# A change to a kernel

A Trainium2 kernel in raw Bass. Each change is traced through the code before it is run; then its result is given, and at the end why.

## The inputs

From the reference program:

~~~python
kernel_name = 'mk_decoder_preln_d1_seqx_r8_6d1da4'
~~~

The reference program's inputs, by name, type and shape:

~~~text
x: float32 [4, 512, 128]
ctx_1024: float32 [4, 77, 128]
mask_BxS2_ik0: int32 [4, 77]
L0_attn_Wq: float32 [128, 128]
L0_attn_bq: float32 [128]
L0_attn_Wk: float32 [128, 128]
L0_attn_bk: float32 [128]
L0_attn_Wv: float32 [128, 128]
L0_attn_bv: float32 [128]
L0_attn_Wo: float32 [128, 128]
L0_attn_bo: float32 [128]
L0_xattn_Wq: float32 [128, 128]
L0_xattn_bq: float32 [128]
L0_xattn_Wk: float32 [128, 128]
L0_xattn_bk: float32 [128]
L0_xattn_Wv: float32 [128, 128]
L0_xattn_bv: float32 [128]
L0_ffn_gate_weight: float32 [8, 128]
L0_ffn_w_gate: float32 [8, 64, 128]
L0_ffn_w_up: float32 [8, 64, 128]
L0_ffn_w_down: float32 [8, 128, 64]
L0_ffn_ws_gate: float32 [128, 128]
L0_ffn_ws_up: float32 [128, 128]
L0_ffn_ws_down: float32 [128, 128]
~~~

## The kernel

This version passes the check below. Parts that the changes do not touch are left out, as marked.

~~~python
from contextlib import ExitStack
import concourse.bass as bass
from concourse import mybir
ALU = mybir.AluOpType
ACT = mybir.ActivationFunctionType
AX_X = mybir.AxisListType.X
F32 = mybir.dt.float32
BF16 = mybir.dt.bfloat16
I32 = mybir.dt.int32
U32 = mybir.dt.uint32
P = 128
B = 4
N = 512
NT = N // P
H = 16
DK = P // H
NK = 77
E = 8
# ... lines 19 to 25 left out
EPS = 1e-5
ROUTE = 2.5
FAR = -1e30
MAX_TILES = [(qt, g, k) for qt, k in enumerate((4, 2, 1, 1)) for g in range(0, 4, k)]
NM = len(MAX_TILES)
XMAX_TILES = [(qt, h, n) for qt in range(NT) for h, n in ((0, 6), (6, 5), (11, 5))]
PIECES = ([[(g, 0, 0)] for g in range(4)]
# ... lines 33 to 35 left out
GROUPS = [(half, e) for half in range(2) for e in range(2)]
NG = len(GROUPS)
SLOTS = 3 * NG
STEPS = 4
HEAD = SLOTS // 3
TPG = len(PIECES)
TILES = TPG * NG
# ... lines 43 to 49 left out
def on_pool(t):
    return t % TPG not in ON_DVE
def applied_before(t, pool):
    return sum(on_pool(x) == pool for x in range(t))
# ... lines 54 to 57 left out
def set_tiles(s):
    return range(TPG * (s // 3) + SETS[s % 3][0], TPG * (s // 3) + SETS[s % 3][1])
def kind_of(t):
    return 0 if t % TPG < 4 else 1 if t % TPG < 8 else 2
def s_tiles(i, j):
    tiles = set_tiles(i)
    return tiles[j:j + 1] if i % 3 < 2 else tiles if j == 0 else ()
def maxima(i, j):
    if 5 <= i < 8:
        return GROUP_3.get((i, j), ())
    if i % 3 < 2:
        n = AHEAD + 5 * (i % 3) + j
        return tuple(range(n, min(n + 1 + (i % 3 == 0 and j == 3), NM)))
    return (j,)
def max_group(s, i):
    grp = i // 3 + 1 + (i % 3 == 2)
    return s + grp // NG, grp % NG
def max_stage(i, s):
    return not (s == B - 1 and i >= SLOTS - 4)
def run_slots(slot):
    for s in range(B):
        for i in range(SLOTS):
            slot(i, s=s, c=s - 1 if s else None, e=s - 2 if s > 1 and i < HEAD else None)
    for i in range(SLOTS):
        slot(i, c=B - 1, e=B - 2 if i < HEAD else None)
    for i in range(HEAD):
        slot(i, e=B - 1)
class Ring:
    def __init__(self, banks, ready, free):
        self.banks, self.ready, self.free, self.uses = banks, ready, free, {}
# ... lines 88 to 92 left out
    def freed(self, key):
        return self.free[self.uses[key] % len(self.banks)]
    def written(self, key):
        return self.uses[key] + 1
    def emptied(self, key):
        return self.uses[key] // len(self.banks) + 1
def decoder_layer(nc, x, ctx_in, mask, w, bias_cols, bias_rows, wgu, wd, gate, squares, decay, sel, iota,
# ... lines 100 to 103 left out
    with ctx:
        def sb(name, shape, dt=F32):
            return ctx.enter_context(nc.sbuf_tensor(name, shape, dt))
# ... lines 107 to 111 left out
        mask_scr = nc.dram_tensor("mask_scr", (NPART, B * NK), BF16, kind="Internal").ap()
        kx_scr = nc.dram_tensor("kx_scr", (NPART, P, B * NK), BF16, kind="Internal").ap()
# ... lines 114 to 116 left out
        bo2 = sb("bo2", [P, P])
        wgu_sb = sb("wgu_sb", [P, 2, FC * P])
        wd_sb = sb("wd_sb", [P, FC, P])
        gate_sb = sb("gate_sb", [P, E])
        id_f = sb("id_f", [P, P])
        id_b = sb("id_b", [P, P], BF16)
        diag_b = sb("diag_b", [P, 4, P], BF16)
# ... lines 124 to 130 stand in the diff
        mask_b = sb("mask_b", [B, NPART, NK], BF16)
        xin = [sb(f"xin{i}", [P, NT, P]) for i in range(2)]
# ... lines 133 to 139 stand in the diff
        xnT = sb("xnT", [P, N])
        qk_r = sb("qk_r", [P, 2, N])
        q_part = sb("q_part", [P, NPART, N], BF16)
        k_part = sb("k_part", [P, NPART, N], BF16)
        Qs = sb("Qs", [P, H, N], BF16)
        Ks = sb("Ks", [P, H, N], BF16)
        Vs = [sb(f"Vs{i}", [P, NT, H, 32]) for i in range(2)]
        mx = sb("mx", [P, NT, 4])
        mx_r = sb("mx_r", [P, NT, 4])
        mx_part = sb("mx_part", [P, NT, P // 4, 4], BF16)
        mxT = sb("mxT", [NPART * 4, N], BF16)
        Ps = sb("Ps", [P, TPG, N])
        Nh = sb("Nh", [P, 2, N])
        den = sb("den", [P, NT * 4, 2])
        at = sb("at", [P, NT, P])
        atT = sb("atT", [P, N])
        x1 = sb("x1", [P, NT, P])
        Kx_all = sb("Kx_all", [P, H * B * NK + P], BF16)
        Kx = Kx_all[:, 0:H * B * NK].rearrange("p (h t) -> p h t", h=H)
# ... lines 159 to 165 stand in the diff
        qx_part = sb("qx_part", [P, NPART, N], BF16)
        Qx = sb("Qx", [P, H, N], BF16)
        mxx = sb("mxx", [P, NT, H])
        mxx_r = sb("mxx_r", [P, NT, H])
        mxx_part = sb("mxx_part", [P, NT, P // H, H], BF16)
        mxxT = sb("mxxT", [NPART * H, N], BF16)
        Px = sb("Px", [P, 8, N])
        cin = Px[0:NK, 0, :].rearrange("p (b d) -> p b d", d=P)
        cT = Px[:, 1, 0:B * NK]
        kx_r = Px[:, 2, 0:B * NK]
        kx_part = Px[:, 3, 0:NPART * B * NK // 2].bitcast(BF16).rearrange("p (i t) -> p i t", i=NPART)
# ... lines 177 to 183 left out
        x2 = sb("x2", [P, NT, P])
# ... lines 185 to 193 left out
        comb_f = sb("comb_f", [P, NT, E])
        comb_r = sb("comb_r", [P, NT, E])
        comb_part = sb("comb_part", [P, NT, P // E, E], BF16)
# ... lines 197 to 202 left out
        yo = x2
        bank = [ctx.enter_context(nc.psum_tensor(f"bank{i}", [P, N], F32)) for i in range(8)]
# ... lines 205 to 234 left out
        s_ln = sem("s_ln")
        s_rstd = sem("s_rstd")
# ... lines 237 to 240 left out
        mx_split = sem("mx_split")
        exp_done = sem("exp_done")
        dec_pool = sem("dec_pool")
# ... lines 244 to 246 left out
        m_ready, m_free = sem("m_ready"), [sem("m_free0"), sem("m_free1")]
        sc_ready, sc_free = sem("sc_ready"), [sem("sc_free0"), sem("sc_free1")]
        sa_ready, sa_free = sem("sa_ready"), [sem("sa_free0")]
        x_ln = sem("x_ln")
        x_rstd = sem("x_rstd")
# ... lines 252 to 254 left out
        xmx_split = sem("xmx_split")
        xpv_done = sem("xpv_done")
        x_norm = sem("x_norm")
        g_step = sem("g_step")
# ... lines 259 to 261 left out
        sc = Ring(bank[0:2], sc_ready, sc_free)
        m = Ring(bank[2:4], m_ready, m_free)
        sa = Ring(bank[4:5], sa_ready, sa_free)
        cb = Ring(bank[5:7], c_ready, c_free)
# ... lines 266 to 268 left out
        def _(pe):
# ... lines 270 to 275 left out
            def turn(ps, src):
                for t in range(NT):
                    last = pe.transpose(ps[:, P * t:P * t + P], src(t), id_f[:, :])
                return last
            def s_front(b):
                pe.wait_ge(s_xn, b + 1)
                ps = use(m, ("xnT", b))
                turn(ps, lambda t: xn[:, t, :]).then_inc(m_ready, 1)
            def s_project(b):
                pe.wait_ge(m.freed(("xnT", b)), m.emptied(("xnT", b)))
                for name, i in (("q", WQ), ("k", WK)):
                    ps = use(m, (name, b))
                    mm(ps[:, :], w_sb[:, i, :], xnT[:, :]).then_inc(m_ready, 1)
            def s_values_in(b):
# ... lines 290 to 292 left out
                last.then_inc(m_ready, 1)
            def s_max(b, grp, n):
                half, e = GROUPS[grp]
                qt, g0, k = MAX_TILES[n]
                wd_ = P * (qt + 1)
                if n == 0 and b == 0 and half == 0:
                    pe.wait_ge(group_in[grp], 128)
                elif n == 0:
                    pe.wait_ge(stack_in[half], 128 * (b + half))
                ps = use(m, ("max", b, grp, n))
# ... lines 303 to 308 left out
                ins.then_inc(m_ready, 1)
            def s_max_turn(b, grp):
                pe.wait_ge(mx_split, 4 * (NG * b + grp) + 4)
                ps = use(m, ("turn", b, grp))
                for t in range(NT):
                    ins = pe.transpose(ps[:, P // 2 * t:P // 2 * (t + 1)].bitcast(BF16),
                                       mx_part[:, t].rearrange("p i h -> p (i h)"), id_b[:, :])
                ins.then_inc(m_ready, 1)
            def s_scores(b, t):
                half, e = GROUPS[t // TPG]
                if t % TPG == 0:
                    pe.wait_ge(max_row, 16 * (NG * b + t // TPG + 1))
                ps = use(sc, (b, t))
                for g, kt, c in PIECES[t % TPG]:
# ... lines 323 to 325 left out
            def s_values(b, s):
                half, e = GROUPS[s // 3]
                if s % 6 == 0:
                    pe.wait_ge(m.freed(("v", b)), m.emptied(("v", b)))
                    use(sa, (b, half))
                ps = sa.bank((b, half))
                done = TILES * b + TPG * (s // 3) + SETS[s % 3][1]
                pe.wait_ge(dec_pool, applied_before(done, True))
                pe.wait_ge(dec_dve, applied_before(done, False))
                pieces = [(i, *piece) for i in range(*SETS[s % 3]) for piece in PIECES[i]]
                for i, g, kt, c in sorted(pieces, key=lambda p: (p[2], p[1])):
                    h = head(half, e, g)
                    last = mm(ps[32 * g:32 * g + 32, P * kt:N], Vs[b % 2][:, kt, h, :], Ps[:, i, c:c + N - P * kt],
                              start=(e == 0 and kt == 0), stop=(e == 1 and kt == 2))
                last.then_inc(pv_done, 1)
            def s_tail(b, half):
                pe.wait_ge(sa_free[0], sa.emptied((b, half)))
                ps = use(cb, ("tail", b, half))
                turn(ps, lambda t: Nh[:, half, P * t:P * t + P]).then_inc(c_ready, 1)
            def s_at(b):
                pe.wait_ge(cb.freed(("tail", b, 1)), cb.emptied(("tail", b, 1)))
                ps = use(cb, ("at", b))
                turn(ps, lambda t: at[:, t, :]).then_inc(c_ready, 1)
            def s_out_proj(b):
                pe.wait_ge(cb.freed(("at", b)), cb.emptied(("at", b)))
# ... lines 351 to 359 left out
            def context():
                pe.wait_ge(ctx_in_s, 16)
                ps = use(cb, "ctx")
                for b in range(B):
                    last = pe.transpose(ps[:, NK * b:NK * b + NK], cin[:, b, :], id_f[0:NK, 0:NK])
                last.then_inc(c_ready, 1)
            def context_keys():
                pe.wait_ge(cb.freed("ctx"), cb.emptied("ctx"))
                ps = use(cb, "kx")
                mm(ps[:, 0:B * NK], w_sb[:, WXK, :], cT[:, :]).then_inc(c_ready, 1)
            def context_values():
                ps = use(cb, "vx")
                for b in range(B):
                    last = mm(ps[0:NK, P * b:P * b + P], cT[:, NK * b:NK * b + NK], w_sb[:, WXV, :])
                last.then_inc(c_ready, 1)
            def c_norm(b):
                pe.wait_ge(x_xn, 2 * b + 1)
                ps = use(cb, ("xn2T", b))
                turn(ps, lambda t: xn2[:, t, :]).then_inc(c_ready, 1)
            def c_queries(b):
                pe.wait_ge(cb.freed(("xn2T", b)), cb.emptied(("xn2T", b)))
                ps = use(cb, ("xq", b))
                mm(ps[:, :], w_sb[:, WXQ, :], xn2T[:, :]).then_inc(c_ready, 1)
            def c_max(b, n):
# ... lines 384 to 388 left out
                qt, h0, k = XMAX_TILES[n]
                ps = use(cb, ("xmax", b, n))
# ... lines 391 to 394 left out
            def c_max_turn(b):
                pe.wait_ge(xmx_split, 4 * b + 4)
                ps = use(cb, ("xturn", b))
                for t in range(NT):
                    ins = pe.transpose(ps[:, P // 2 * t:P // 2 * (t + 1)].bitcast(BF16),
                                       mxx_part[:, t].rearrange("p i h -> p (i h)"), id_b[:, :])
                ins.then_inc(c_ready, 1)
            def c_score(b, t):
# ... lines 403 to 406 left out
                at_ = (B * h + b) * NK
                mm(ps[:, :], Kx_all[:, at_:at_ + P], Qx[:, h, :]).then_inc(c_ready, 1)
            def c_values(b, v):
                if v == 0 and b == 0:
                    pe.wait_ge(cb.freed("vx"), cb.emptied("vx"))
                for t in range(4 * v, 4 * v + 4):
                    pe.wait_ge(cb.freed(("xs", b, t)), cb.emptied(("xs", b, t)))
# ... lines 414 to 420 left out
            def c_tail(b, half):
                pe.wait_ge(xa_free[0], xa.emptied((b, half)))
                ps = use(cb, ("xtail", b, half))
                turn(ps, lambda t: Nx[:, half, P * t:P * t + P]).then_inc(c_ready, 1)
            def experts_in(b):
# ... lines 426 to 430 left out
                turn(ps, lambda t: xe[:, t, :]).then_inc(c_ready, 1)
            def logits(b):
                pe.wait_ge(cb.freed(("xeT", b)), cb.emptied(("xeT", b)))
# ... lines 434 to 441 left out
            def weights(b):
                pe.wait_ge(g_step, 13 * b + 13)
                ps = use(cb, ("comb", b))
                for t in range(NT):
                    ins = pe.transpose(ps[:, P // 2 * t:P // 2 * (t + 1)].bitcast(BF16),
                                       comb_part[:, t].rearrange("p i e -> p (i e)"), id_b[:, :])
                ins.then_inc(c_ready, 1)
            def expert_weight(b, c):
                if c == 0:
                    pe.wait_ge(cb.freed(("comb", b)), cb.emptied(("comb", b)))
                ps = use(cb, ("wt", b, c))
                mm(ps[:, :], sel_b[:, c, :], combT[:, :]).then_inc(c_ready, 1)
            def expert_out(b, c):
                key = ("wt", b, c) if c < FC - 1 else ("up", b, c)
                pe.wait_ge(cb.freed(key), cb.emptied(key))
# ... lines 457 to 464 left out
            def slot(i, s=None, c=None, e=None):
                for j in range(STEPS):
                    at_ = (i, j)
                    if s is not None:
                        for t in s_tiles(i, j):
# ... lines 470 to 474 left out
                        if at_ == (10, 3) and s < B - 1:
# ... lines 476 to 478 left out
                        if s < B - 1:
# ... lines 480 to 496 left out
                    if c is not None:
# ... lines 498 to 521 left out
                    if e is not None:
# ... lines 523 to 555 left out
            for n in range(NM):
# ... lines 557 to 564 left out
        def _(sp):
# ... lines 566 to 582 left out
            def first_stacks(grp):
                sp.wait_ge(scr_out, 32)
                hs = heads(*GROUPS[grp])
                for s in range(NPART):
                    sp.dma_start(*stack_cols(Qs, q_scr, DK * NPART * s, 0, DK * NPART, hs)).then_inc(group_in[grp], 16)
                for row, at_, n in key_rows():
                    sp.dma_start(*stack_cols(Ks, k_scr, row, at_, n, hs)).then_inc(group_in[grp], 16)
            def stacks_in(b, half):
                if b:
                    sp.wait_ge(sc_ready, sc.written((b - 1, TILES // 2 * (half + 1) - 1)))
# ... lines 593 to 597 left out
            def s_max_rows(b, grp):
                key = ("turn", b, grp)
                sp.wait_ge(m.freed(key), m.emptied(key))
                sp.dma_start(Qs[KM:P, heads(*GROUPS[grp]), :], mxT[:, :]).then_inc(max_row, 16)
            def load_x(b):
# ... lines 603 to 605 left out
                sp.dma_start(xin[b % 2][:, :, :], x_v[b]).then_inc(x_in[b % 2], 16)
            def x_keys():
# ... lines 608 to 616 left out
                for i in range(NPART):
                    sp.dma_start(Kx[KX + i:KX + i + 1, :, :],
                                 mask_scr[i:i + 1].unsqueeze(1).broadcast_to([1, H, B * NK])).then_inc(mask_rows, 16)
# ... lines 620 to 627 left out
            def c_max_rows(b):
                key = ("xturn", b)
                sp.wait_ge(cb.freed(key), cb.emptied(key))
                sp.dma_start(Qx[KM:P, :, :], mxxT[:, :]).then_inc(xmax_row, 16)
            def store_y(b):
                sp.wait_ge(xa_free[0], xa.emptied(("y", b)))
                sp.dma_start(out_v[b], yo[:, :, :]).then_inc(y_out, 16)
            def slot(i, s=None, c=None, e=None):
                if s is not None:
                    if s < B - 1 and i == 6:
                        parts_out(s + 1)
                    if i == 2 and 1 <= s < B - 1:
# ... lines 640 to 642 left out
                if c is not None:
                    if i == 3:
                        x_queries(c)
                if s is not None and s < B - 1 and i == 6:
                    stacks_in(s + 1, 0)
                if s is not None and i % 3 == 1 and not (s == B - 1 and i == 10):
                    s_max_rows(s + (i == 10), (i // 3 + 1) % NG)
                if s == 0 and i == 5:
                    x_keys()
                if c is not None and i == 6:
                    c_max_rows(c)
                if e is not None and i == HEAD - 1:
# ... lines 655 to 661 left out
            sp.dma_start(dec[:, :, :], decay).then_inc(dec_in, 16)
# ... lines 663 to 673 left out
            sp.dma_start(Kx[KM:P, :, :], ones_b[:, 0:B * NK].unsqueeze(1).broadcast_to([NPART, H, B * NK]))\
# ... lines 675 to 680 left out
            s_max_rows(0, 0)
            sp.dma_start(iota_sb[:, :], iota).then_inc(ffn_in, 16)
            sp.dma_start(gate_sb[:, :], gate).then_inc(ffn_in, 16)
            sp.dma_start(wd_sb[:, :, :], wd.rearrange("c f h -> f c h")).then_inc(ffn_in, 16)
            for i in range(2):
                sp.dma_start(wgu_sb[:, i, :], wgu[i]).then_inc(ffn_in, 16)
            run_slots(slot)
# ... lines 688 to 696 stand in the diff
                else:
                    pool.wait_ge(cb.freed("bo2"), cb.emptied("bo2"))
                pool.wait_ge(x_in[b % 2], 16 * (b // 2 + 1))
# ... lines 700 to 712 stand in the diff
                pool.wait_ge(cb.freed("bo2"), cb.emptied("bo2"))
# ... lines 714 to 732 stand in the diff
            pool.memset(ones_b[:, :], 1.0).then_inc(pre_pool, 1)
            zero(Qs).then_inc(pre_pool, 1)
            pool.wait_ge(pre_pool, 2)
            s_norm_step(0)
            pool.memset(Vs[0][:, :, :, :], 0.0)
            pool.memset(mx_part[:, :, :, :], 0.0).then_inc(pre_pool, 1)
            pool.wait_ge(pre_pool, 3)
# ... lines 740 to 745 left out
            pool.memset(combT[:, :], 0.0)
            pool.memset(sel_b[:, :, :], 0.0)
            for part in (mxx_part, comb_part):
                pool.memset(part[:, :, :, :], 0.0)
            pool.memset(Vx[:, :, :, :], 0.0).then_inc(pre_pool, 1)
            pool.wait_ge(pre_pool, 6)
            for e in range(2):
# ... lines 753 to 758 stand in the diff
        def _(act):
# ... lines 760 to 767 stand in the diff
                    last = act.activation(xn[:, t, :], xin[b % 2][:, t, :], ACT.Identity, bias=nmr[:, t:t + 1],
                                          scale=rstd[:, t:t + 1])
                last.then_inc(s_xn, 1)
            def s_front(b):
                act.wait_ge(m_ready, m.written(("xnT", b)))
                copy(xnT[:, :], m.bank(("xnT", b))[:, :]).then_inc(m.freed(("xnT", b)), 1)
            def s_queries_keys(b):
                for i, name, part in ((0, "q", q_part), (1, "k", k_part)):
                    act.wait_ge(m_ready, m.written((name, b)))
                    act.wait_ge(scr_out, 32 * b)
                    act.activation(part[:, 0, :], m.bank((name, b))[:, :], ACT.Identity, bias=bcol[:, i:i + 1])\
                       .then_inc(s_p0, 1)
            def s_values_in(b):
                act.wait_ge(m_ready, m.written(("v", b)))
# ... lines 782 to 785 left out
                for e in range(2):
                    src = m.bank(("v", b))[:, :].rearrange("p (t g e d) -> p t g e d", t=NT, e=2, d=DK)[:, :, :, e, :]
                    last = copy(Vs[b % 2][:, :, e:H:2, DK * e:DK * e + DK], src)
                last.then_inc(m.freed(("v", b)), 1)
            def s_max_row(b, grp):
                key = ("turn", b, grp)
                act.wait_ge(m_ready, m.written(key))
                act.wait_ge(max_row, 16 * (NG * b + grp))
                copy(mxT[:, :], m.bank(key)[0:NPART * 4, 0:N // 2].bitcast(BF16)).then_inc(m.freed(key), 1)
            def s_exp(b, i, t):
                act.wait_ge(sc_ready, sc.written((b, t)))
                act.wait_ge(pv_done, max(SLOTS * b + i - 2, 0))
                act.activation(Ps[:, t % TPG, :], sc.bank((b, t))[:, :], ACT.Exp, scale=SCALE)\
                   .then_inc(sc.freed((b, t)), 1)
            def s_out(b, half):
                act.wait_ge(pv_done, SLOTS * b + 6 * half + 6)
                if b:
                    act.wait_ge(c_ready, cb.written(("tail", b - 1, half)))
                copy(Nh[:, half, :], sa.bank((b, half))[:, :]).then_inc(sa_free[0], 1)
            def s_at(b):
                act.wait_ge(c_ready, cb.written(("at", b)))
                copy(atT[:, :], cb.bank(("at", b))[:, :]).then_inc(cb.freed(("at", b)), 1)
            def context():
                act.wait_ge(c_ready, cb.written("ctx"))
                copy(cT[:, :], cb.bank("ctx")[:, 0:B * NK]).then_inc(cb.freed("ctx"), 1)
            def context_keys():
                act.wait_ge(c_ready, cb.written("kx"))
# ... lines 813 to 820 stand in the diff
                last.then_inc(x_xn, 1)
            def c_norm(b):
                act.wait_ge(c_ready, cb.written(("xn2T", b)))
                copy(xn2T[:, :], cb.bank(("xn2T", b))[:, :]).then_inc(cb.freed(("xn2T", b)), 1)
            def c_queries(b):
                act.wait_ge(c_ready, cb.written(("xq", b)))
# ... lines 827 to 829 left out
            def c_max_row(b):
                key = ("xturn", b)
                act.wait_ge(c_ready, cb.written(key))
                act.wait_ge(xmax_row, 16 * b)
                copy(mxxT[:, :], cb.bank(key)[0:NPART * H, 0:N // 2].bitcast(BF16)).then_inc(cb.freed(key), 1)
            def c_exp(b, t):
                key = ("xs", b, t)
                act.wait_ge(c_ready, cb.written(key))
                act.wait_ge(pre_pool, 8)
                act.wait_ge(xpv_done, 4 * b + max(t // 4 - 1, 0))
                act.activation(Px[0:NK, t % 8, :], cb.bank(key)[0:NK, :], ACT.Exp, scale=SCALE)\
                   .then_inc(cb.freed(key), 1)
            def c_out(b, half):
# ... lines 843 to 850 stand in the diff
                last.then_inc(x_xn, 1)
            def experts_in(b):
                act.wait_ge(c_ready, cb.written(("xeT", b)))
                copy(xeT[:, :], cb.bank(("xeT", b))[:, :]).then_inc(cb.freed(("xeT", b)), 1)
            def logits(b):
                key = ("logits", b)
                act.wait_ge(c_ready, cb.written(key))
                act.activation(eg[:, :, :], cb.bank(key)[:, 0:NT * E].rearrange("p (t e) -> p t e", e=E),
                               ACT.Exp, scale=-1.0).then_inc(cb.freed(key), 1)
            def expert(b, c):
                act.wait_ge(c_ready, cb.written(("gate", b, c)))
                if c > 1:
                    act.wait_ge(cb.freed(("gate", b, c - 2)), cb.emptied(("gate", b, c - 2)))
                act.activation(th[:, c % 2, :], cb.bank(("gate", b, c))[:, :], ACT.Tanh, scale=0.5)\
                   .then_inc(tanh_done, 1)
            def weights(b):
                key = ("comb", b)
                act.wait_ge(c_ready, cb.written(key))
                copy(combT[0:NPART * E, :], cb.bank(key)[0:NPART * E, 0:N // 2].bitcast(BF16)).then_inc(cb.freed(key), 1)
            def slot(i, s=None, c=None, e=None):
                for j in range(STEPS):
                    at_ = (i, j)
                    if s is not None:
                        for t in s_tiles(i, j):
                            s_exp(s, i, t)
                        if at_ == (10, 3) and s < B - 1:
# ... lines 877 to 881 left out
                        elif s < B - 1:
# ... lines 883 to 895 left out
                    if c is not None:
# ... lines 897 to 916 left out
                    if e is not None:
# ... lines 918 to 934 left out
            s_norm_apply(0)
            s_front(0)
            act.wait_ge(w_in, 16 * 2)
            s_queries_keys(0)
            s_values_in(0)
            s_max_row(0, 0)
# ... lines 941 to 947 stand in the diff
                dve.wait_ge(steps, at_ + 1)
# ... lines 949 to 966 stand in the diff
                    key = (name, b)
                    dve.wait_ge(s_p0, 2 * b + 1 + i)
                    dve.scalar_tensor_tensor(qk_r[:, i, :], m.bank(key)[:, :], bcol[:, i:i + 1], part[:, 0, :],
                                             ALU.add, ALU.subtract).then_inc(m.freed(key), 1)
                for i, name, part in ((0, "q", q_part), (1, "k", k_part)):
                    dve.wait_ge(m.freed((name, b)), m.emptied((name, b)))
                    dve.tensor_copy(part[:, 1, :], qk_r[:, i, :]).then_inc(s_split, 1)
                for i, part in ((0, q_part), (1, k_part)):
                    dve.wait_ge(s_split, 4 * b + 1 + i)
                    dve.tensor_tensor(part[:, 2, :], qk_r[:, i, :], part[:, 1, :], ALU.subtract)\
                       .then_inc(s_split, 1)
            def s_max(b, grp, n):
                key = ("max", b, grp, n)
                qt, g, k = MAX_TILES[n]
                dve.wait_ge(m_ready, m.written(key))
                if n == 0:
                    dve.wait_ge(mx_split, 4 * (NG * b + grp))
# ... lines 984 to 1011 stand in the diff
                dve.reciprocal(d[:, :, :], v[:, :, 16:32:8]).then_inc(steps, 1)
                dve.wait_ge(steps, steps_at + 1)
                for e in range(2):
                    to = dst[:, :, 64 * half:64 * half + 64].rearrange("p t (g c) -> p t g c", g=4)
                    last = dve.tensor_tensor(to[:, :, :, DK * e:DK * e + DK],
                                             v[:, :, DK * e:DK * e + DK].rearrange("p (t g) d -> p t g d", g=4),
                                             d[:, :, e:e + 1].rearrange("p (t g) o -> p t g o", g=4)
                                             .broadcast_to([P, NT, 4, DK]), ALU.mult)
                last.then_inc(cb.freed(key), 1)
            def s_tail(b, half):
                if half:
                    dve.wait_ge(cb.freed(("tail", b, 0)), cb.emptied(("tail", b, 0)))
                elif b:
                    dve.wait_ge(c_ready, cb.written(("at", b - 1)))
                normalise(half, ("tail", b, half), den, at, s_norm, 2 * b + half)
            def s_result(b):
                key = ("out", b)
                dve.wait_ge(c_ready, cb.written(key))
# ... lines 1030 to 1032 left out
                dve.tensor_tensor(x1[:, :, :], cb.bank(key)[:, :].rearrange("p (t d) -> p t d", d=P),
                                  xb[:, :, :], ALU.add).then_inc(cb.freed(key), 1)
            def output_bias():
                dve.wait_ge(c_ready, cb.written("bo2"))
                dve.wait_ge(w2_in, 16 * 2)
                dve.tensor_tensor(bo2[:, :], cb.bank("bo2")[:, 0:P], brow[:, 0, :], ALU.add)\
                   .then_inc(cb.freed("bo2"), 1)
            def context_keys():
                dve.wait_ge(kx_p0, 1)
                dve.scalar_tensor_tensor(kx_r[:, :], cb.bank("kx")[:, 0:B * NK], bcol[:, 3:4], kx_part[:, 0, :],
                                         ALU.add, ALU.subtract).then_inc(cb.freed("kx"), 1)
                dve.wait_ge(cb.freed("kx"), cb.emptied("kx"))
                dve.tensor_copy(kx_part[:, 1, :], kx_r[:, :]).then_inc(kx_split, 1)
                dve.wait_ge(kx_split, 1)
                dve.tensor_tensor(kx_part[:, 2, :], kx_r[:, :], kx_part[:, 1, :], ALU.subtract).then_inc(kx_split, 2)
            def context_values():
                dve.wait_ge(c_ready, cb.written("vx"))
                dve.wait_ge(pre_pool, 7)
                dve.wait_ge(w2_in, 16 * 2)
                for e in range(2):
                    src = cb.bank("vx")[0:NK, :].rearrange("p (b g e d) -> p b g e d", b=B, e=2, d=DK)[:, :, :, e, :]
                    bv = brow[0:NK, 1:2, :].rearrange("p o (g e d) -> p o g e d", e=2, d=DK)[:, :, :, e, :]\
                        .broadcast_to([NK, B, H // 2, DK])
                    last = dve.tensor_tensor(Vx[0:NK, :, e:H:2, DK * e:DK * e + DK], src, bv, ALU.add)
                last.then_inc(cb.freed("vx"), 1)
            def mask_parts():
                dve.wait_ge(mask_in, 32)
                dve.tensor_scalar(mask_s[:, 0, :], mask_i[:, :], 1.0, 10000.0 / SCALE,
                                  ALU.subtract, ALU.mult).then_inc(mask_step, 1)
                dve.wait_ge(mask_step, 1)
                dve.tensor_copy(mask_b[:, 0, :], mask_s[:, 0, :]).then_inc(mask_step, 1)
                dve.wait_ge(mask_step, 2)
                dve.tensor_tensor(mask_s[:, 1, :], mask_s[:, 0, :], mask_b[:, 0, :], ALU.subtract)\
                   .then_inc(mask_step, 1)
                dve.wait_ge(mask_step, 3)
                dve.tensor_copy(mask_b[:, 1, :], mask_s[:, 1, :]).then_inc(mask_step, 1)
                dve.wait_ge(mask_step, 4)
                dve.tensor_tensor(mask_b[:, 2, :], mask_s[:, 1, :], mask_b[:, 1, :], ALU.subtract)\
# ... lines 1071 to 1079 stand in the diff
                dve.scalar_tensor_tensor(qx_r, cb.bank(key)[:, :], bcol[:, 2:3], qx_part[:, 0, :],
                                         ALU.add, ALU.subtract).then_inc(cb.freed(key), 1)
                dve.wait_ge(cb.freed(key), cb.emptied(key))
                dve.tensor_copy(qx_part[:, 1, :], qx_r).then_inc(x_split, 1)
                dve.wait_ge(x_split, 2 * b + 1)
                dve.tensor_tensor(qx_part[:, 2, :], qx_r, qx_part[:, 1, :], ALU.subtract)\
                   .then_inc(x_split, 1)
            def c_max(b, n):
                key = ("xmax", b, n)
                qt, h, k = XMAX_TILES[n]
# ... lines 1090 to 1100 stand in the diff
                normalise(half, ("xtail", b, half), denx, atx, x_norm, 3 * b + half)
            def c_result(b):
                dve.wait_ge(cb.freed(("xtail", b, 1)), cb.emptied(("xtail", b, 1)))
# ... lines 1104 to 1112 stand in the diff
                dve.tensor_scalar(sg[:, :, :], eg[:, :, :], 1.0, None, ALU.add).then_inc(g_step, 1)
                dve.wait_ge(g_step, at_ + 1)
                dve.reciprocal(eg[:, :, :], sg[:, :, :]).then_inc(g_step, 1)
                dve.wait_ge(g_step, at_ + 2)
                for t in range(NT):
                    last = dve.max(top[:, t, :], eg[:, t, :])
                last.then_inc(g_step, 1)
                dve.wait_ge(g_step, at_ + 3)
                for t in range(NT):
                    dve.max_index(topi[:, t, :], top[:, t, :], eg[:, t, :])
                dve.scalar_tensor_tensor(wsum[:, :, :], top[:, :, 0:1], 1e-20, top[:, :, 1:2], ALU.add, ALU.add)\
                   .then_inc(g_step, 1)
            def routing_weights(b):
# ... lines 1126 to 1128 left out
                dve.wait_ge(g_step, at_ + 4)
                dve.tensor_copy(topf[:, :, :], topi[:, :, 0:2])
                dve.reciprocal(wsum[:, :, :], wsum[:, :, :]).then_inc(g_step, 1)
                dve.wait_ge(g_step, at_ + 5)
                dve.scalar_tensor_tensor(topw[:, :, :], top[:, :, 0:2], ROUTE, wsum[:, :, :].broadcast_to([P, NT, 2]),
                                         ALU.mult, ALU.mult).then_inc(g_step, 1)
                for k in range(2):
                    last = dve.tensor_tensor(hot[:, k], iota_sb[:, :].unsqueeze(1).broadcast_to([P, NT, E]),
                                             topf[:, :, k:k + 1].broadcast_to([P, NT, E]), ALU.is_equal)
                last.then_inc(g_step, 1)
                dve.wait_ge(g_step, at_ + 7)
                for k in range(2):
                    last = dve.tensor_tensor(comb[:, k], hot[:, k], topw[:, :, k:k + 1].broadcast_to([P, NT, E]),
                                             ALU.mult)
# ... lines 1143 to 1152 stand in the diff
                dve.wait_ge(tanh_done, FC * b + c + 1)
                dve.scalar_tensor_tensor(ga[:, :], th[:, c % 2, :], 1.0, cb.bank(("gate", b, c))[:, :],
                                         ALU.add, ALU.mult).then_inc(cb.freed(("gate", b, c)), 1)
                dve.wait_ge(c_ready, cb.written(("up", b, c)))
                dve.wait_ge(cb.freed(("gate", b, c)), cb.emptied(("gate", b, c)))
                dve.scalar_tensor_tensor(hm[:, c, :], ga[:, :], 0.5, cb.bank(("up", b, c))[:, :],
                                         ALU.mult, ALU.mult).then_inc(cb.freed(("up", b, c)), 1)
            def expert_weight(b, c):
                if c < FC - 1:
                    key = ("wt", b, c)
                    dve.wait_ge(c_ready, cb.written(key))
                    dve.wait_ge(cb.freed(("up", b, c)), cb.emptied(("up", b, c)))
                    dve.tensor_tensor(hm[:, c, :], hm[:, c, :], cb.bank(key)[:, :], ALU.mult)\
                       .then_inc(cb.freed(key), 1)
            def result(b):
                dve.wait_ge(xa_ready, b + 1)
                dve.tensor_tensor(yo[:, :, :], xa.bank(("y", b))[:, :].rearrange("p (t d) -> p t d", d=P), x2[:, :, :],
                                  ALU.add).then_inc(xa_free[0], 1)
            def slot(i, s=None, c=None, e=None):
                for j in range(STEPS):
                    at_ = (i, j)
                    if s is not None:
# ... lines 1175 to 1177 left out
                        if j == 0 and i % 3:
                            s_decay(s, set_tiles(i - 1)[-1])
                        if at_ == (5, 3) and s < B - 1:
                            s_front(s + 1)
                        if at_ == (7, 2):
                            s_tail(s, 0)
# ... lines 1184 to 1191 stand in the diff
                                dve.wait_ge(w2_in, 16 * 2)
                                dve.tensor_copy(bv_b[:, :], bcol[:, 4:5].broadcast_to([P, P])).then_inc(bias_sum, 1)
                                dve.wait_ge(pre_pool, 7)
                                dve.tensor_copy(sel_b[0:NPART * E, :, :], sel_f[:, :, :]).then_inc(consts, 1)
                            elif at_ == (4, 3):
                                output_bias()
                                context_keys()
                                context_values()
                    if c is not None:
                        for n in X_MAX.get(at_, ()):
                            c_max(c, n)
                        if at_ == (0, 3):
                            s_tail(c, 1)
# ... lines 1205 to 1223 stand in the diff
                        elif at_ == (1, 1):
# ... lines 1225 to 1232 stand in the diff
                            expert_weight(e, 0)
                        elif at_ == (2, 2):
                            expert(e, 2)
                            expert_weight(e, 1)
                        elif at_ == (2, 3):
                            expert_weight(e, 2)
                        elif at_ == (3, 0):
                            expert(e, 3)
                        elif at_ == (3, 1):
                            expert_weight(e, 3)
                        elif at_ == (3, 2):
                            expert(e, 4)
                        elif at_ == (3, 3):
# ... lines 1246 to 1252 stand in the diff
            dve.tensor_copy(diag_b[:, :, :], diag_f[:, :].unsqueeze(1).broadcast_to([P, 4, P])).then_inc(consts, 1)
            dve.wait_ge(w_in, 32)
            s_front(0)
            dve.wait_ge(pre_pool, 3)
            for n in range(NM):
                s_max(0, 0, n)
            for n in range(AHEAD):
                s_max(0, 1, n)
            run_slots(slot)
def kernel(**inputs):
# ... lines 1263 to 1295 left out
    out = nc.dram_tensor("out", (B, N, P), F32, kind="ExternalOutput").ap()
    decoder_layer(nc, out=out, **args)
    return run(nc, [arrays], core_ids=[0]).results[0]["out"]
~~~

## The check

Each version is built for the chip and then run in the instruction-level simulator with its race detector on. The run must end, and the outputs must be finite and agree with the reference within bounds. A version can fail by a data race, a semaphore race, a deadlock, NaN or inf, wrong values, a read of memory that it has not written, or a refusal by the build. The simulator fills memory that was never written with NaN and refuses most reads of bytes that still belong to an earlier tile.

## Change 1, to the kernel above

~~~diff
--- before.py
+++ after.py
@@ -124,7 +124,6 @@
         dec = sb("dec", [P, 3, N])
         sel_b = sb("sel_b", [P, 4, P], BF16)
         iota_sb = sb("iota_sb", [P, E])
-        half_pow = sb("half_pow", [P, NT])
         ones_b = sb("ones_b", [NPART, N], BF16)
         mask_i = sb("mask_i", [B, NK], I32)
         mask_s = sb("mask_s", [B, 2, NK])
@@ -133,7 +132,7 @@
         xb = sb("xb", [P, NT, P])
         stats = sb("stats", [P, NT, 6])
         mv = sb("mv", [P, NT, 2])
-        ve = sb("ve", [P, NT])
+        half_pow = sb("half_pow", [P, NT])
         rstd = sb("rstd", [P, NT])
         nmr = sb("nmr", [P, NT])
         xn = sb("xn", [P, NT, P])
@@ -159,7 +158,6 @@
         Vx = sb("Vx", [P, B, H, 32])
         statsx = sb("statsx", [P, NT, 6])
         mvx = sb("mvx", [P, NT, 2])
-        vex = sb("vex", [P, NT])
         rstdx = sb("rstdx", [P, NT])
         nmrx = sb("nmrx", [P, NT])
         xn2, xn2T, qx_r = xn, xnT, qk_r[:, 0, :]
@@ -688,9 +686,15 @@
             sp.wait_ge(y_out, 16 * B)
         @block.gpsimd
         def _(pool):
+            def norm_scale(mv_, r, nm, ready, at_, steps, steps_at):
+                pool.wait_ge(ready, at_)
+                pool.tensor_scalar(r[:, :], mv_[:, :, 1], EPS, None, ALU.add).then_inc(steps, 1)
+                pool.wait_ge(steps, steps_at + 1)
+                pool.tensor_tensor(r[:, :], r[:, :], half_pow[:, :], ALU.pow).then_inc(steps, 1)
+                pool.wait_ge(steps, steps_at + 2)
+                pool.scalar_tensor_tensor(nm[:, :], mv_[:, :, 0], -1.0, r[:, :], ALU.mult, ALU.mult).then_inc(steps, 1)
             def s_norm_step(b):
-                pool.wait_ge(s_ln, 4 * b + 3)
-                pool.tensor_tensor(rstd[:, :], ve[:, :], half_pow[:, :], ALU.pow).then_inc(s_rstd, 1)
+                norm_scale(mv, rstd, nmr, s_ln, 2 * b + 2, s_rstd, 3 * b)
             def s_bias(b):
                 if b:
                     pool.wait_ge(cb.freed(("out", b - 1)), cb.emptied(("out", b - 1)))
@@ -700,13 +704,37 @@
                 pool.tensor_tensor(xb[:, :, :], xin[b % 2][:, :, :], bo2[:, :].unsqueeze(1).broadcast_to([P, NT, P]),
                                    ALU.add).then_inc(xb_done, 1)
             def x_norm_step(b, k):
-                pool.wait_ge(x_ln, 8 * b + 4 * k + 3)
-                pool.tensor_tensor(rstdx[:, :], vex[:, :], half_pow[:, :], ALU.pow).then_inc(x_rstd, 1)
-            def decay_tiles(b, s):
-                for t in filter(on_pool, set_tiles(s)):
-                    pool.wait_ge(sc.freed((b, t)), sc.emptied((b, t)))
-                    pool.tensor_tensor(Ps[:, t % TPG, :], Ps[:, t % TPG, :], dec[:, kind_of(t), :],
-                                       ALU.mult).then_inc(dec_pool, 1)
+                norm_scale(mvx, rstdx, nmrx, x_ln, 4 * b + 2 * k + 2, x_rstd, 6 * b + 3 * k)
+            def s_decay(b, t):
+                pool.wait_ge(sc.freed((b, t)), sc.emptied((b, t)))
+                pool.tensor_tensor(Ps[:, t % TPG, :], Ps[:, t % TPG, :], dec[:, kind_of(t), :],
+                                   ALU.mult).then_inc(dec_pool, 1)
+            def split(src, rest, part, steps, at_):
+                pool.tensor_copy(part[:, :, 0, :], src[:, :, :]).then_inc(steps, 1)
+                pool.wait_ge(steps, at_ + 1)
+                pool.tensor_tensor(rest[:, :, :], src[:, :, :], part[:, :, 0, :], ALU.subtract).then_inc(steps, 1)
+                pool.wait_ge(steps, at_ + 2)
+                pool.tensor_copy(part[:, :, 1, :], rest[:, :, :]).then_inc(steps, 1)
+                pool.wait_ge(steps, at_ + 3)
+                pool.tensor_tensor(part[:, :, 2, :], rest[:, :, :], part[:, :, 1, :], ALU.subtract)\
+                   .then_inc(steps, 1)
+            def s_max_split(b, grp):
+                for n in (NM - 2, NM - 1):
+                    key = ("max", b, grp, n)
+                    pool.wait_ge(m.freed(key), m.emptied(key))
+                if b or grp:
+                    before = ("turn", b, grp - 1) if grp else ("turn", b - 1, NG - 1)
+                    pool.wait_ge(m_ready, m.written(before))
+                split(mx, mx_r, mx_part, mx_split, 4 * (NG * b + grp))
+            def c_max_split(b):
+                for n in range(len(XMAX_TILES) - 2, len(XMAX_TILES)):
+                    key = ("xmax", b, n)
+                    pool.wait_ge(cb.freed(key), cb.emptied(key))
+                split(mxx, mxx_r, mxx_part, xmx_split, 4 * b)
+            def routing_split(b):
+                at_ = 13 * b
+                pool.wait_ge(g_step, at_ + 9)
+                split(comb_f, comb_r, comb_part, g_step, at_ + 9)
             def clear_scratch():
                 pool.wait_ge(consts, 2)
                 pool.wait_ge(kscr_out, 16)
@@ -714,19 +742,30 @@
                 pool.wait_ge(cb.freed("vx"), cb.emptied("vx"))
                 pool.memset(Px[:, :, :], 0.0).then_inc(pre_pool, 1)
             def slot(i, s=None, c=None, e=None):
-                if c is not None and i == 2:
-                    x_norm_step(c, 0)
-                if s is not None:
-                    decay_tiles(s, i)
-                    if i == 3 and s < B - 1:
-                        s_norm_step(s + 1)
-                if c is not None:
-                    if i == 11:
-                        x_norm_step(c, 1)
-                if s is not None and i == 5:
-                    s_bias(s)
-                if s == 0 and i == 9:
-                    clear_scratch()
+                for j in range(STEPS):
+                    at_ = (i, j)
+                    if s is not None:
+                        for t in filter(on_pool, s_tiles(i, j)):
+                            s_decay(s, t)
+                        if at_ == (10, 2) and s < B - 1:
+                            s_max_split(s + 1, 0)
+                        elif at_ in ((1, 3), (4, 3), (7, 3)):
+                            s_max_split(s, i // 3 + 1)
+                        if at_ == (3, 3) and s < B - 1:
+                            s_norm_step(s + 1)
+                        if at_ == (5, 3):
+                            s_bias(s)
+                        if s == 0 and at_ == (9, 3):
+                            clear_scratch()
+                    if c is not None:
+                        if at_ == (2, 0):
+                            x_norm_step(c, 0)
+                        elif at_ == (6, 1):
+                            c_max_split(c)
+                        elif at_ == (11, 3):
+                            x_norm_step(c, 1)
+                    if e is not None and at_ == (1, 3):
+                        routing_split(e)
             def zero(stack):
                 return pool.memset(stack[:, :, :].rearrange("p h t -> p (h t)").bitcast(F32), 0.0)
             pool.memset(half_pow[:, :], -0.5)
@@ -753,6 +792,7 @@
                 pool.memset(Vs[1][:, :, e:H:2, 16 + 8 * e:24 + 8 * e], 1.0)
                 last = pool.memset(Vx[:, :, e:H:2, 16 + 8 * e:24 + 8 * e], 1.0)
             last.then_inc(pre_pool, 1)
+            s_max_split(0, 0)
             pool.wait_ge(dec_in, 16)
             run_slots(slot)
         @block.scalar
@@ -760,8 +800,7 @@
             def copy(dst, src):
                 return act.activation(dst, src, ACT.Copy)
             def s_norm_apply(b):
-                act.wait_ge(s_ln, 4 * b + 4)
-                act.wait_ge(s_rstd, b + 1)
+                act.wait_ge(s_rstd, 3 * b + 3)
                 if b:
                     act.wait_ge(m_ready, m.written(("xnT", b - 1)))
                 for t in range(NT):
@@ -813,8 +852,7 @@
                 act.activation(kx_part[:, 0, :], cb.bank("kx")[:, 0:B * NK], ACT.Identity, bias=bcol[:, 3:4])\
                    .then_inc(kx_p0, 1)
             def c_norm_apply(b):
-                act.wait_ge(x_ln, 8 * b + 4)
-                act.wait_ge(x_rstd, 2 * b + 1)
+                act.wait_ge(x_rstd, 6 * b + 3)
                 for t in range(NT):
                     last = act.activation(xn2[:, t, :], x1[:, t, :], ACT.Identity, bias=nmrx[:, t:t + 1],
                                           scale=rstdx[:, t:t + 1])
@@ -843,8 +881,7 @@
                 act.wait_ge(xpv_done, 4 * b + 2 * half + 2)
                 copy(Nx[:, half, :], xa.bank((b, half))[:, :]).then_inc(xa_free[0], 1)
             def experts_apply(b):
-                act.wait_ge(x_ln, 8 * b + 8)
-                act.wait_ge(x_rstd, 2 * b + 2)
+                act.wait_ge(x_rstd, 6 * b + 6)
                 for t in range(NT):
                     last = act.activation(xe[:, t, :], x2[:, t, :], ACT.Identity, bias=nmrx[:, t:t + 1],
                                           scale=rstdx[:, t:t + 1])
@@ -941,7 +978,7 @@
             run_slots(slot)
         @block.vector
         def _(dve):
-            def norm_stats(src, st, mv_, ve_, steps, at_):
+            def norm_stats(src, st, mv_, steps, at_):
                 for t in range(NT):
                     last = dve.bn_stats(st[:, t, :], src[:, t, :])
                 last.then_inc(steps, 1)
@@ -949,18 +986,11 @@
                 for t in range(NT):
                     last = dve.bn_aggr(mv_[:, t, :], st[:, t, :])
                 last.then_inc(steps, 1)
-                dve.wait_ge(steps, at_ + 2)
-                dve.tensor_scalar(ve_[:, :], mv_[:, :, 1], EPS, None, ALU.add).then_inc(steps, 1)
-            def norm_shift(mv_, r, nm, steps, scale_sem, scale_at):
-                dve.wait_ge(scale_sem, scale_at)
-                dve.scalar_tensor_tensor(nm[:, :], mv_[:, :, 0], -1.0, r[:, :], ALU.mult, ALU.mult).then_inc(steps, 1)
             def s_stats(b):
                 dve.wait_ge(x_in[b % 2], 16 * (b // 2 + 1))
                 if b:
                     dve.wait_ge(s_xn, b)
-                norm_stats(xin[b % 2], stats, mv, ve, s_ln, 4 * b)
-            def s_shift(b):
-                norm_shift(mv, rstd, nmr, s_ln, s_rstd, b + 1)
+                norm_stats(xin[b % 2], stats, mv, s_ln, 2 * b)
             def s_front(b):
                 dve.wait_ge(scr_out, 32 * b)
                 for i, name, part in ((0, "q", q_part), (1, "k", k_part)):
@@ -984,28 +1014,12 @@
                 w_ = P * (qt + 1)
                 dve.tensor_reduce(mx[:, qt, g:g + k], m.bank(key)[:, 0:k * w_].rearrange("p (h k) -> p h k", k=w_),
                                   axis=AX_X, op=ALU.max, negate=True).then_inc(m.freed(key), 1)
-                if n == NM - 1:
-                    for other in (("max", b, grp, n - 1), key):
-                        dve.wait_ge(m.freed(other), m.emptied(other))
-                    if b or grp:
-                        before = ("turn", b, grp - 1) if grp else ("turn", b - 1, NG - 1)
-                        dve.wait_ge(m_ready, m.written(before))
-                    split(mx, mx_r, mx_part, mx_split, 4 * (NG * b + grp))
             def s_decay(b, t):
                 if b == 0 and t == ON_DVE[0]:
                     dve.wait_ge(dec_in, 16)
                 dve.wait_ge(sc.freed((b, t)), sc.emptied((b, t)))
                 dve.tensor_tensor(Ps[:, t % TPG, :], Ps[:, t % TPG, :], dec[:, kind_of(t), :],
                                   ALU.mult).then_inc(dec_dve, 1)
-            def split(src, rest, part, steps, at_):
-                dve.tensor_copy(part[:, :, 0, :], src[:, :, :]).then_inc(steps, 1)
-                dve.wait_ge(steps, at_ + 1)
-                dve.tensor_tensor(rest[:, :, :], src[:, :, :], part[:, :, 0, :], ALU.subtract).then_inc(steps, 1)
-                dve.wait_ge(steps, at_ + 2)
-                dve.tensor_copy(part[:, :, 1, :], rest[:, :, :]).then_inc(steps, 1)
-                dve.wait_ge(steps, at_ + 3)
-                dve.tensor_tensor(part[:, :, 2, :], rest[:, :, :], part[:, :, 1, :], ALU.subtract)\
-                   .then_inc(steps, 1)
             def normalise(half, key, d, dst, steps, steps_at):
                 v = cb.bank(key)[:, :].rearrange("p (u c) -> p u c", c=32)
                 dve.wait_ge(c_ready, cb.written(key))
@@ -1071,9 +1085,7 @@
                    .then_inc(mask_step, 1)
             def c_stats(b):
                 dve.wait_ge(cb.freed(("out", b)), cb.emptied(("out", b)))
-                norm_stats(x1, statsx, mvx, vex, x_ln, 8 * b)
-            def c_shift(b):
-                norm_shift(mvx, rstdx, nmrx, x_ln, x_rstd, 2 * b + 1)
+                norm_stats(x1, statsx, mvx, x_ln, 4 * b)
             def c_front(b):
                 key = ("xq", b)
                 dve.wait_ge(x_p0, b + 1)
@@ -1090,11 +1102,6 @@
                 dve.wait_ge(c_ready, cb.written(key))
                 dve.tensor_reduce(mxx[:, qt, h:h + k], cb.bank(key)[:, 0:k * NK].rearrange("p (h k) -> p h k", k=NK),
                                   axis=AX_X, op=ALU.max, negate=True).then_inc(cb.freed(key), 1)
-            def c_max_split(b):
-                for n in range(len(XMAX_TILES) - 2, len(XMAX_TILES)):
-                    key = ("xmax", b, n)
-                    dve.wait_ge(cb.freed(key), cb.emptied(key))
-                split(mxx, mxx_r, mxx_part, xmx_split, 4 * b)
             def c_tail(b, half):
                 if half:
                     dve.wait_ge(cb.freed(("xtail", b, 0)), cb.emptied(("xtail", b, 0)))
@@ -1104,9 +1111,7 @@
                 dve.wait_ge(y_out, 16 * b)
                 dve.tensor_tensor(x2[:, :, :], x1[:, :, :], atx[:, :, :], ALU.add).then_inc(x_norm, 1)
                 dve.wait_ge(x_norm, 3 * b + 3)
-                norm_stats(x2, statsx, mvx, vex, x_ln, 8 * b + 4)
-            def c_result_shift(b):
-                norm_shift(mvx, rstdx, nmrx, x_ln, x_rstd, 2 * b + 2)
+                norm_stats(x2, statsx, mvx, x_ln, 4 * b + 2)
             def routing(b):
                 at_ = 13 * b
                 dve.wait_ge(cb.freed(("logits", b)), cb.emptied(("logits", b)))
@@ -1143,10 +1148,6 @@
                 last.then_inc(g_step, 1)
                 dve.wait_ge(g_step, at_ + 8)
                 dve.tensor_tensor(comb_f[:, :, :], comb[:, 0], comb[:, 1], ALU.add).then_inc(g_step, 1)
-            def routing_split(b):
-                at_ = 13 * b
-                dve.wait_ge(g_step, at_ + 9)
-                split(comb_f, comb_r, comb_part, g_step, at_ + 9)
             def expert(b, c):
                 if c:
                     dve.wait_ge(cb.freed(("up", b, c - 1)), cb.emptied(("up", b, c - 1)))
@@ -1184,8 +1185,6 @@
                         if s < B - 1:
                             if at_ == (2, 2):
                                 s_stats(s + 1)
-                            elif at_ == (4, 0):
-                                s_shift(s + 1)
                         if s == 0:
                             if at_ == (2, 0):
                                 mask_parts()
@@ -1205,19 +1204,13 @@
                         elif at_ == (1, 3):
                             s_result(c)
                             c_stats(c)
-                        elif at_ == (2, 2):
-                            c_shift(c)
                         elif at_ == (3, 3):
                             c_front(c)
-                        elif at_ == (6, 1):
-                            c_max_split(c)
                         elif at_ == (11, 0):
                             c_tail(c, 0)
                         elif at_ == (11, 1):
                             c_tail(c, 1)
                             c_result(c)
-                        elif at_ == (11, 3):
-                            c_result_shift(c)
                     if e is not None:
                         if at_ == (1, 0):
                             routing(e)
@@ -1225,8 +1218,6 @@
                             expert(e, 0)
                         elif at_ == (1, 2):
                             routing_weights(e)
-                        elif at_ == (1, 3):
-                            routing_split(e)
                         elif at_ == (2, 0):
                             expert(e, 1)
                         elif at_ == (2, 1):
@@ -1246,7 +1237,6 @@
                             result(e)
             dve.memset(Ks[P // 2:P, :, :].rearrange("p h t -> p (h t)").bitcast(F32), 0.0).then_inc(pre_dve, 1)
             s_stats(0)
-            s_shift(0)
             dve.wait_ge(id_in, 16)
             dve.wait_ge(diag_in, 16)
             dve.tensor_copy(id_b[:, :], id_f[:, :])
~~~

### Trace

1. The diff in order.
 - `ve` and `vex` go. `half_pow` keeps its shape [P, NT] at a new place, so SBUF use shrinks.
 - Pool gains `norm_scale` (EPS add, pow, negative shift) on `rstd`/`nmr` and `rstdx`/`nmrx`, counting on `s_rstd` and `x_rstd`.
 - `decay_tiles` becomes per-tile `s_decay`. `split` and its three users move to Pool (`mx`, `mxx`, `comb_f`, semaphores `mx_split`, `xmx_split`, `g_step`).
 - Pool's `slot` gains a j loop, and `s_max_split(0, 0)` is added before `dec_in`.
 - ACT's three norm waits become `s_rstd` 3b+3, `x_rstd` 6b+3 and 6b+6.
 - DVE loses the EPS add, the shifts and the splits. `s_ln` steps become 2 per batch and `x_ln` steps 4 per batch.

2. Counts for the self norm. DVE `norm_stats(..., s_ln, 2 * b)` increments twice: b=0 gives 2, b=1 gives 4, b=3 gives 8. Pool waits `2 * b + 2`, the same numbers. Pool increments `s_rstd` three times from 3b, waiting 3b+1 and 3b+2 between dependent operations. ACT waits 3b+3, after both `rstd` and `nmr`. Counts close.

3. Counts for the cross norm. `c_stats` uses base 4b and `c_result` base 4b+2. Pool waits 4b+2 for k=0 and 4b+4 for k=1. `x_rstd` runs 6b to 6b+3 to 6b+6; b=3 ends at 24. ACT's waits match.

4. Does `s_stats(b)` overwrite `mv` while Pool still reads it for b-1? DVE waits `s_xn >= b`. ACT posts that after waiting `s_rstd` 3(b-1)+3, which is Pool's final read of `mv`. Pool's write of `rstd` for b follows the `s_ln` count, hence follows ACT's reads for b-1.

5. Does `c_stats(b)` at (1,3) overwrite `mvx` under `x_norm_step(b-1, 1)`? The removed `c_result_shift` used to hold DVE for Pool's pow. What remains is `routing(e)` at (1,0) with e = c-1, which waits `cb.freed(("logits", b))`. ACT posts that after the PE logits, which follow the `xeT` turn of `xe`, which ACT wrote after `x_rstd` 6(b-1)+6. The c block at (1,3) is later on DVE, so the chain holds. With c=0 there is no earlier reader. `c_result(b)` at (11,1) follows `c_front(b)`, which waits `x_p0`, downstream of `c_norm_apply` and `x_rstd` 6b+3. Closed.

6. `xn2` aliases `xn`. ACT's `s_norm_apply(s+1)` no longer waits for a DVE increment made at (4,0). It still waits for the earlier `xnT` turn, and ACT's own `c_norm` waits `c_ready` for `xn2T` before copying. ACT's slot positions are left out (883 to 916). No printed line puts the apply ahead of `c_norm`; this stays a small residue.

7. `s_max_split`. NM = 1+2+4+4 = 11. Pool waits on `m.freed` for n=9 and n=10, then on the earlier turn's `m_ready`. ScalarE and VectorE queues are strict FIFO, and bank counts are cumulative, so earlier reduces are covered. In the other direction, DVE `s_max` at n=0 waits `mx_split >= 4*(NG*b+grp)`: 4 for (0,1), 16 for (1,0), 60 for (3,3). Every earlier split has finished reading `mx`. `mx_part` is overwritten only after the previous turn was written, and its unwritten rows come from a Pool memset waited at `pre_pool` 3.

8. Number of splits. The preamble does (0,0). Each s does groups 1, 2, 3 at (1,3), (4,3), (7,3), and (s+1,0) at (10,2) when s < 3. That is 1 + 12 + 3 = 16 = NG*B, in ascending order, so each base equals the running count.

9. Do the new positions form a cycle? For ordinary groups the maxima are n=4..8 in slot i%3==0 and n=9, 10 at j=0, 1 of the next, fitting an AHEAD of 4. DVE finishes the group at (10,1), ahead of Pool's (10,2). DVE next needs the split at n=0, at (2,0), after Pool's (1,3). Pool's decay at (1,2) or (10,2) needs the exp of the same step, whose scores are in that step's s block. PE's printed `at_ == (10, 3)` branch fits a turn after Pool's (10,2). GROUP_3 ends before slot 8, and Pool splits it at (7,3). The exact PE turn and ACT row positions are left out.

10. Preamble. DVE runs `s_max(0, 0, n)` for all eleven, then `s_max(0, 1, 0)` waits `mx_split` 4. Pool reaches its split after memsets and `pre_pool` 6, plus `s_norm_step(0)`, whose statistics DVE produced at the start. ACT's `s_max_row(0, 0)` follows the turn. No printed wait returns to the decays. Pool lines 740 to 745 are left out.

11. `x_norm_step(c, 0)` now comes after the slot 2 decays. At i%3==2 these all lie at j=0 and need ACT's exps from (2,0). ACT would block only if `c_norm_apply` preceded those exps. The old partner `c_shift` stood at (2,2), which suggests a later place, but the position is hidden. At (3,3), (5,3), (9,3) and (11,3) the decays come first, as before. `clear_scratch` remains the eighth `pre_pool` increment.

12. `c_max_split` at (6,1). It waits for the last two of XMAX_TILES. The next `c_max(b+1, 0)` writes `mxx` with only a `c_ready` wait, so does it race Pool's reads? PE produced that tile after `c_max_turn(b)`, which waits `xmx_split >= 4 * b + 4`, all four Pool steps. Ordered. `mxx_part` is reused after the xmax frees, which lie behind the previous turn on PE.

13. `g_step` now has two incrementers. DVE reaches 13b+9 with `comb_f`; Pool waits for it and adds four, giving 13b+13. Could DVE's next routing increment first? `expert_weight(e, 0)` at (2,1) waits for the `wt` tile, made from `combT` after PE's `weights` waited 13b+13. So the next batch starts from a settled count. `comb_f`, `comb_r` and `comb_part` are protected by the same chain.

14. Legality and visibility. All moved operands are SBUF, so the PSUM ban on GpSimd does not apply. The Trainium skill's GPSIMD page warns that consecutive Pool instructions are not a barrier across cores; each dependent pair here has a wait, and all operands keep their own partitions. `half_pow` is memset before the `pre_pool` waits. `Ring.uses` is filled by the PE body, traced first. `scalar_tensor_tensor` on Pool is new; the Trainium skill does not say whether Pool accepts it, a residual build risk.

15. Arithmetic. The same EPS add, power -0.5, -mean*rstd and three-way bf16 split are computed in the same order. The fp32-to-bf16 copy moves engine, but each residual is taken from the stored part, so the sum is preserved.

16. Weighing. No fault follows from the printed lines. The riskiest new access is Pool's read of `mvx` for the second norm against DVE's next `c_stats`; `dve.wait_ge(cb.freed(("logits", b)), cb.emptied(("logits", b)))` closes it. What remains is the hidden slot positions and the operation's acceptance on Pool. The forecast is a pass.

Verdict before the run: it passes the check (chance of passing: 84 in 100).

### Result

The version was refused by the build.

~~~text
ValueError: I-2979: Engine Pool is invalid for TensorScalarPtr instruction. Must be DVE. A scalar_tensor_tensor runs only on the Vector engine (DVE), and the compiler refuses the program. Use nc.vector.scalar_tensor_tensor
  line 687, in decoder_layer: @block.gpsimd
  line 775, in _: s_norm_step(0)
  line 697, in s_norm_step: norm_scale(mv, rstd, nmr, s_ln, 2 * b + 2, s_rstd, 3 * b)
  line 695, in norm_scale: pool.scalar_tensor_tensor(nm[:, :], mv_[:, :, 0], -1.0, r[:, :], ALU.mult, ALU.mult).then_inc(steps, 1)
~~~

## Trying a fix

Step 14 left open whether Pool takes `scalar_tensor_tensor`; I-2979 answers that only DVE does. `norm_scale`'s third operation, line 695, moved it to `gpsimd`, and all three norms share it. The repair needs -mean*rstd from Pool-legal operations, the count staying three: negate beforehand into `nm`, then multiply by `r` on Pool.

~~~diff
--- before.py
+++ after.py
@@ -689,9 +689,10 @@
             def norm_scale(mv_, r, nm, ready, at_, steps, steps_at):
                 pool.wait_ge(ready, at_)
+                pool.tensor_scalar(nm[:, :], mv_[:, :, 0], -1.0, None, ALU.mult)
                 pool.tensor_scalar(r[:, :], mv_[:, :, 1], EPS, None, ALU.add).then_inc(steps, 1)
                 pool.wait_ge(steps, steps_at + 1)
                 pool.tensor_tensor(r[:, :], r[:, :], half_pow[:, :], ALU.pow).then_inc(steps, 1)
                 pool.wait_ge(steps, steps_at + 2)
-                pool.scalar_tensor_tensor(nm[:, :], mv_[:, :, 0], -1.0, r[:, :], ALU.mult, ALU.mult).then_inc(steps, 1)
+                pool.tensor_tensor(nm[:, :], nm[:, :], r[:, :], ALU.mult).then_inc(steps, 1)
             def s_norm_step(b):
                 norm_scale(mv, rstd, nmr, s_ln, 2 * b + 2, s_rstd, 3 * b)
~~~

The refused form is gone; Pool keeps `tensor_scalar` and `tensor_tensor`. The negation precedes the counted EPS add on the same partitions, so the wait for `steps_at + 1` covers it, and ACT's counts stay 3b+3, 6b+3 and 6b+6. Writing `nm` earlier is as safe as writing `r` there. The negation is exact, so rounding is unchanged. The build stopped early, so a slot-order deadlock or race may still be hidden; a pass is likelier. Chance of passing: 80 in 100.

The patched version passed the check.

The pass confirms that Pool accepts the split form and that the counts of three per call hold in the check; the patched version was not run on a chip. This cures the fault: the shift stays on Pool with no order added. It gives up only the single fused instruction, so each `norm_scale` call issues four compute instructions instead of three. The other printed `scalar_tensor_tensor` calls are under `dve`, so no further place needs mending.

## Why change 1 failed

The deciding rule is the builder's: an operation has to be one that its engine accepts, wherever its operands lie. Before the change, `norm_shift` issued this operation through `dve`, the one engine allowed to run it. Semaphores, shapes and values play no part, since the build stops at the first call, `s_norm_step(0)`.

On a chip. The build refuses this version, so no program exists and nothing reaches a chip.

The trace in hindsight. Step 14 had the deciding line in hand: it calls `scalar_tensor_tensor` on Pool new and "a residual build risk", and step 16 names the operation's acceptance again, yet forecasts a pass. What step 14 offers for the move, operands in SBUF that keep their own partitions, answers the PSUM ban and the hazard between cores, but not whether Pool accepts the operation.

The printed code gave a hint: the `scalar_tensor_tensor` calls printed in the passing kernel are on `dve`, while Pool's printed compute is `memset` and `tensor_tensor`. That is no proof. `tensor_copy` is named for GpSimd by the Trainium skill's GPSIMD page, but `tensor_scalar`, which the change also moves to Pool, had no printed Pool precedent either, and step 14 did not name it as a risk. The patched version shows that it passes there.

Step 16 named the read of `mvx` as the riskiest new access, although step 5 had closed it. The counts in steps 2, 3, 8 and 13 hold.

To carry over. When a change moves instructions from one engine to another, check each moved operation by name for acceptance on the new engine, apart from where its operands lie; `scalar_tensor_tensor` is refused on Pool.
